# A change to a kernel

A Trainium2 kernel in raw Bass. Each change is traced through the code before it is run; then its result is given, and at the end why.

## The inputs

The reference program's inputs, by name, type and shape:

~~~text
x: float32 [64, 128, 256]
ctx_1024: float32 [64, 128, 256]
L0_xattn_Wq: float32 [256, 16]
L0_xattn_bq: float32 [16]
L0_xattn_Wout: float32 [256, 256]
L0_xattn_bout: float32 [256]
L0_ffn_w_gate: float32 [704, 256]
L0_ffn_w_up: float32 [704, 256]
L0_ffn_w_down: float32 [256, 704]
~~~

## The kernel

This version passes the check below. Parts that the changes do not touch are left out, as marked.

~~~python
import math
from contextlib import ExitStack
import concourse.bass as bass
from concourse import mybir
ALU = mybir.AluOpType
ACT = mybir.ActivationFunctionType
AX = mybir.AxisListType
F32 = mybir.dt.float32
F16 = mybir.dt.float16
BF16 = mybir.dt.bfloat16
U16 = mybir.dt.uint16
U32 = mybir.dt.uint32
P = 128
B, L, D = 64, 128, 256
DH = 16
HEADS = D // DH
FF = 704
K_TOP = 12
BLK = 16
NBX = D // BLK
NBH = FF // BLK
ROWS8 = L // HEADS
LN_EPS = 1e-5
KC = D // P
DCH = 2 * FF // P
LOCH = (FF + P - 1) // P
HALF = FF - (LOCH - 1) * P
UP = 1.0 + 2.0 ** -23
DOWN = 1.0 - 2.0 ** -23
SIXTH = UP / 6.0
TINY = 1e-12
# ... lines 32 to 34 left out
STICKY = 1.0 + 2.0 ** -9
ANCHOR_FLOOR = 1.6 * 512.0
ANCHOR_BIAS = math.sqrt(ANCHOR_FLOOR)
ANCHOR_SLOPE = math.sqrt(math.sqrt(1024.0) - ANCHOR_BIAS) / 1.95
TINY_FLOOR = 2.0 ** -100
X_SCALE = 2.0 ** 11
QT = 4
NQ = B // QT
AHEAD = 4
SLOT = P // QT
NO = NQ // 2
PAD = SLOT + DH
GU_CH = 2 * FF // P
SEGS = [(256 * c, 256 * min(2, GU_CH - c)) for c in range(0, GU_CH, 2)] + [(256 * GU_CH + FF * j, FF) for j in range(2)]
WCOLS = 256 * GU_CH + 2 * FF
N_GU = len(SEGS) - 2
W_FIRST = 2
NP = B // 2
IH = BLK // 2
RUN_H, RUN_X = 2 * NBH, 2 * NBX
K_H, K_HQ, K_XQ, K_W, K_R = 3, 3, 4, 4, 3
NS = 2 * (NBH + NBX)
SC0 = -2
DA = D + 1
FIRST, END = -4, NP + 4
A_BANK = (4, 6, 0, 1)
PICK_BANK = (2, 3, 5, 7)
N_PIECES = 4
def need(eng, sem, count):
    if not isinstance(count, int) or count > 0:
        eng.wait_ge(sem, count)
def high_half(ap):
    return ap.bitcast(U16).rearrange("p (n two) -> p n two", two=2)[:, :, 1]
def build(nc, x, ctx, wq, bq, wout, bout, w_gate, w_up, w_down, out):
    es = ExitStack()
    with es:
        def sb(name, shape, dt=F32):
            return es.enter_context(nc.sbuf_tensor(name, shape, dt))
        def sem(name):
            return es.enter_context(nc.semaphore(name))
        g_dram = nc.dram_tensor("g_scratch", [P, 2 * P], F32, kind="Internal").ap()
        w_dram = nc.dram_tensor("w_scratch", [P, 2 * P], F32, kind="Internal").ap()
        a_dram = nc.dram_tensor("a_scratch", [B * ROWS8, DA], F32, kind="Internal").ap()
        xs = sb("xs", [P, B, D])
        ident = sb("ident", [P, P])
        ident16 = sb("ident16", [P, P], F16)
# ... lines 81 to 111 left out
        a_rb = sb("a_rb", [P, 2, QT, 2, DH])
        wq_x = sb("wq_x", [P, KC, PAD])
        a_xT = sb("a_xT", [P, 2, 2 * QT, P])
        qT = sb("qT", [P, 2, P + 1])
# ... lines 116 to 136 left out
        sh = sb("sh", [P, 2, 2 * NS], BF16)
        sl = sb("sl", [P, 2, 2 * NS], F16)
        hb = sb("hb", [P, 2 * FF])
        y_h = sb("y_h", [P, 2 * FF])
# ... lines 141 to 146 left out
        attn = w_raw[:, 2 * FF:2 * FF + 4 * DA].rearrange("p (a t n) -> p a t n", a=2, t=2)
        xn = w_q[0][:, :].bitcast(F32)[:, 0:4 * D].rearrange("p (a n) -> p a n", a=2)
        y_x = w_raw[:, 2 * FF + 4 * DA + 2 * D:2 * FF + 4 * DA + 4 * D]
        a_xTf = a_xT[:, :, :, :].rearrange("p a c n -> p (a c n)")
        pick = w_raw[:, 0:4 * P].rearrange("p (j l) -> p j l", j=4)
        of = a_xTf[:, 4 * D:8 * D].rearrange("p (a n) -> p a n", a=4)
        sq_out = w_raw[:, 2 * FF + 4 * DA + 4 * D:2 * FF + 4 * DA + 6 * D].rearrange("p (t n) -> p t n", t=2)
        h_g = w_q[1][:, 0:2 * FF].bitcast(U16)
        z_y = w_raw[:, 2 * FF:4 * FF]
        z_c = w_q[1][:, 2 * FF:4 * FF].bitcast(U16)
        z_t = w_q[1][:, 4 * FF:6 * FF].bitcast(U16)
        ctx16 = ctx_sb[:, :, :, :].rearrange("p a t d -> p (a t d)").bitcast(F16)
        hq = ctx16[:, 0:8 * FF].rearrange("p (a t n) -> p a t n", a=2, t=2)
        xq = ctx16[:, 8 * FF:8 * FF + 8 * D].rearrange("p (a t w n) -> p a t w n", a=2, t=2, w=2)
        d_prod = ctx16[:, 4 * FF:8 * FF].bitcast(F32)
        hqT = sb("hqT", [P, 4, DCH, P], F16)
        xqT = a_xTf[:, 0:4 * D].bitcast(F16).rearrange("p (a c n) -> p a c n", a=2, n=P)
        a_cT = hqT[:, :, :, :].rearrange("p a c n -> p (a c n)").bitcast(F32)[:, 0:4 * QT * P].rearrange(
            "p (a c n) -> p a c n", a=2, n=P)
        ps = es.enter_context(nc.psum_tensor("ps", [P, 8, 512], F32))
        def bank(k):
            return ps[:, k, :]
        def bank16(k):
            return ps[:, k, :].bitcast(F16).rearrange("p (c n) -> p c n", n=P)
        s = {n: sem(n) for n in (
            "w_loaded", "d_loaded", "c_steps", "small_loaded", "late_loaded", "x_loaded0", "x_loaded1", "x_loaded2", "x_loaded3",
            "c_loaded0", "c_loaded1", "c_loaded2", "c_loaded3", "attn_loaded0", "attn_loaded1",
            "stored0", "stored1", "stored2", "stored3", "consts", "w_steps", "w_pool", "w_spread", "w_lo", "w_hi", "w_split", "root_set", "w_tr", "w_ev",
            "stats", "pool_a", "r_wide", "wq_sum", "r_ev", "wq_mid", "trx", "trc", "evx", "evc", "proj", "octet", "k_ev", "qk_ev", "v_tr", "v_ev",
            "q_bias", "g_done", "g_col", "g_ev", "g_io", "t_steps", "t_pe", "t_exp", "t_io", "a_io0", "a_io1", "a_io2", "a_io3", "m_sums", "pick_set", "picked",
            "x1_done", "sq_done", "pool_st", "xn_ready", "x_max", "sc_steps", "sh_done", "sl", "x_split", "yx_done", "x4_steps",
            "h_steps", "h_split", "yh_done", "h4_steps", "loh", "z_lo", "z_scale", "z_sh", "z_sl", "z_y", "z_split", "z_grid", "z_done", "z_out", "o_done",
            "hT0", "hT1", "hT2", "hT3", "xT0", "xT1", "gate_done", "gu_done", "sil_done", "d_done")}
        x_loaded = [s["x_loaded0"], s["x_loaded1"], s["x_loaded2"], s["x_loaded3"]]
        c_loaded = [s["c_loaded0"], s["c_loaded1"], s["c_loaded2"], s["c_loaded3"]]
        stored = [s["stored0"], s["stored1"], s["stored2"], s["stored3"]]
        a_io = [s["a_io0"], s["a_io1"], s["a_io2"], s["a_io3"]]
        hT = [s["hT0"], s["hT1"], s["hT2"], s["hT3"]]
        xT = [s["xT0"], s["xT1"]]
        attn_loaded = [s["attn_loaded0"], s["attn_loaded1"]]
        def gu_out(i):
            p = i % 2
            return ps[:, 3 * p:3 * p + 3, :].rearrange("p k n -> p (k n)")
        def chunks_of(w, g):
            o, n = SEGS[g]
            r = RUN_H if n == FF else RUN_X
            return w[:, o:o + n].rearrange("p (c ih r) -> p c ih r", ih=IH, r=r)
        def product(g):
            o, n = SEGS[g]
            return (hb if g < N_GU else d_prod)[:, FF * (g % 2):FF * (g % 2) + n]
        def runs_of(g):
            o, n = SEGS[g]
            r = RUN_H if n == FF else RUN_X
            return product(g).rearrange("p (ih c r) -> p c ih r", ih=IH, r=r)
        def scratch(w, g):
            o, n = SEGS[g]
            return w[:, FF * max(0, g - N_GU):FF * max(0, g - N_GU) + n]
        def turn(i):
            k = i - W_FIRST
            return k // 2 if k >= 0 and k % 2 == 0 and k // 2 < N_GU else None
        def seg_at(g):
            return 7 + K_W * g + (7 if g >= N_GU else 0)
        def scaled_at(g):
            return seg_at(g) + 1 if g <= N_GU else seg_at(g) - 2
        def finish_at(g):
            return seg_at(g) + (2 if g == N_GU else 1)
        def tile_of(w, t):
            return w.rearrange("p (ih t r) -> p t ih r", ih=IH, t=2)[:, t]
        def pair_ok(n):
            return 0 <= n < NP
        def tile_ok(i):
            return 0 <= i < B
        def scaled(st):
            h, x = pair_ok(st - 1), pair_ok(st + 2)
            if st == NP:
                return None
            return (0 if h else RUN_H, NS if x else RUN_H) if h or x else None
        FILLS = []
        for part in range(2):
            for kc in range(KC):
                FILLS.append(("gu", part, kc, 0))
                FILLS.append(("gu", part, kc, 1))
        for part in range(2):
            n = DCH if part == 0 else LOCH
            for c0 in range(0, n, 4):
                FILLS.append(("d", part, c0, min(4, n - c0)))
        EARLY, GU_FILLS = 4, 2 * 2 * KC
        def evacuate_weights(eng, fills):
            for f in fills:
                kind, part, a, b = FILLS[f]
                eng.wait_ge(s["w_tr"], f + 1)
                src = bank16(f % 4 if f < GU_FILLS else 6 + f % 2)
                if kind == "gu":
                    last = eng.activation(guT[part][:, a, b * FF:(b + 1) * FF].rearrange("p (ih c il) -> p c ih il", ih=IH, il=2),
                                          src.rearrange("p c n -> p (c n)")[:, b * (FF % P):b * (FF % P) + FF].rearrange(
                                              "p (c ih il) -> p c ih il", ih=IH, il=2), ACT.Copy)
                else:
                    flat = src.rearrange("p c n -> p (c n)")
                    whole = b - 1 if part == 1 and a + b == LOCH else b
                    dst = (dT_hi if part == 0 else dT_lo)[:, a:a + b, :].rearrange("p c n -> p (c n)")
                    if whole < b:
                        eng.activation(dst[0:HALF, whole * D:b * D], flat[0:HALF, whole * D:b * D], ACT.Copy)
                    last = eng.activation(dst[:, 0:whole * D], flat[:, 0:whole * D], ACT.Copy)
                last.then_inc(s["w_ev"], 1)
        block = es.enter_context(nc.Block())
        @block.sync
        def _(sp):
            def load_x(i):
                if i >= AHEAD:
                    sp.wait_ge(s["stats"], 2 * (i - AHEAD + 1))
                sp.dma_start(xs[:, QT * i:QT * (i + 1), :], x[QT * i:QT * (i + 1)].rearrange("b l d -> l b d")
                             ).then_inc(x_loaded[i % AHEAD], 16)
            def load_c(i):
                if i >= AHEAD:
                    sp.wait_ge(s["trc"], 2 * (i - AHEAD + 1))
                sp.dma_start(ctx_sb[:, i % AHEAD], ctx[QT * i:QT * (i + 1)].rearrange("b l d -> l b d")
                             ).then_inc(c_loaded[i % AHEAD], 16)
# ... lines 264 to 295 left out
            def load_attn(n):
                if n >= 4:
                    sp.wait_ge(s["x1_done"], n - 1)
                if n == 2 or n % (NP // 4) == 0:
                    sp.wait_ge(a_io[n // (NP // 4)], 16)
                for t in range(2):
                    row = (2 * n + t) * ROWS8 * DA
                    sp.dma_start(attn[:, n % 2, t, :], bass.AP(a_dram.tensor, row, [[0, HEADS], [DA, ROWS8], [1, DA]])
                                 ).then_inc(attn_loaded[n % 2], 16)
            def turn_h(i):
                if i // 2 == NP - 1:
                    sp.wait_ge(s["z_done"], i % 2 + 1)
                else:
                    if i // 2 >= NP - 3:
                        sp.wait_ge(s["z_lo"], i // 2 - NP + 4)
                    else:
                        sp.wait_ge(s["loh"], i + 1)
                    sp.wait_ge(s["h4_steps"], K_HQ * (i // 2 + 1))
                need(sp, s["d_done"], i - 3)
                sp.dma_start_transpose(hqT[:, i % 4, :, :], hq[:, (i // 2) % 2, i % 2, :]).then_inc(hT[i % 4], 16)
            def turn_x(n):
                sp.wait_ge(s["x4_steps"], K_XQ * (n + 1))
                need(sp, s["gu_done"], 2 * (n - 1))
                sp.dma_start_transpose(xqT[:, n % 2, :, :], xq[:, n % 2].rearrange("p t w n -> p (t w n)")).then_inc(xT[n % 2], 16)
            def store(q):
                sp.wait_ge(s["o_done"], q + 1)
                sp.dma_start(out[2 * q:2 * q + 2].rearrange("b l d -> l b d"), of[:, 2 * (q % 2):2 * (q % 2) + 2, :]
                             ).then_inc(stored[q % 2], 16)
            def store_last(t):
                sp.wait_ge(s["z_out"], t + 1)
                sp.dma_start(out[2 * NP - 2 + t], of[:, 2 * ((NP - 1) % 2) + t, :]).then_inc(stored[2 + t], 16)
            def store_attn(g):
                sp.wait_ge(s["t_steps"], 12 + g)
                sp.dma_start(a_dram[P * g:P * (g + 1), :], a_sb[:, g, :]).then_inc(a_io[g], 16)
            store_attn(0)
            store_attn(1)
            load_attn(2)
            store_attn(2)
            store_attn(3)
            load_attn(3)
            for st in range(FIRST, END):
                if pair_ok(st - 3) and st <= NP + 1:
                    turn_h(2 * st - 6)
                    turn_h(2 * st - 5)
                if pair_ok(st + 1):
                    turn_x(st + 1)
                if pair_ok(st - 4) and st < NP:
                    store(st - 4)
                if st == NP + 1:
                    store(NP - 4)
                    turn_h(2 * NP - 2)
                    store(NP - 3)
                    turn_h(2 * NP - 1)
                    store(NP - 2)
                    store_last(0)
                    store_last(1)
                if pair_ok(st + 6) and st + 6 >= 4:
                    load_attn(st + 6)
            sp.wait_ge(stored[0], 16 * (NP // 2))
            sp.wait_ge(stored[1], 16 * (NP // 2 - 1))
            for t in range(2):
                sp.wait_ge(stored[2 + t], 16)
        @block.gpsimd
        def _(pool):
            pool.memset(wq_sb[:], 0.0).then_inc(s["consts"], 1)
            pool.memset(bq_col[:], 0.0).then_inc(s["consts"], 1)
            pool.memset(ident[:], 0.0).then_inc(s["consts"], 1)
            pool.memset(ones[:], 1.0).then_inc(s["consts"], 1)
            pool.memset(neg_half[:], -0.5)
            pool.memset(neg_one[:], -1.0)
            pool.memset(dT_lo[:, LOCH - 1, :], 0.0)
            pool.memset(eps_sb[:], LN_EPS).then_inc(s["consts"], 1)
            pool.wait_ge(s["consts"], 5)
            pool.affine_select(out=ident[:], in_=ident[:], compare_op=ALU.not_equal, fill=1.0, base=0,
                               pattern=[[-1, P]], channel_multiplier=1).then_inc(s["consts"], 1)
            pool.wait_ge(s["consts"], 6)
            pool.tensor_copy(ident16[:], ident[:]).then_inc(s["consts"], 1)
            def w_lo(g):
                pool.wait_ge(s["w_hi"], g + 1)
                if g + 1 < N_GU:
                    pool.wait_ge(s["w_steps"], finish_at(g + 1) + 3)
                pool.tensor_tensor(chunks_of(w_q[1], g), runs_of(g), chunks_of(w_q[0], g), ALU.subtract
                                   ).then_inc(s["w_lo"], 1)
            def rstd_a(i):
                p = i % 2
                pool.wait_ge(s["stats"], 2 * (i + 1))
                nm = neg_mean[:, QT * i:QT * (i + 1)]
                pool.tensor_tensor(nm, a_mv[:, p, :, 0], neg_one[:, :], ALU.mult)
                pool.tensor_tensor(a_ve[:, p], a_mv[:, p, :, 1], eps_sb[:, :], ALU.add).then_inc(s["pool_a"], 1)
                pool.wait_ge(s["pool_a"], 2 * i + 1)
                pool.tensor_tensor(a_r[:, p], a_ve[:, p], neg_half[:, :], ALU.pow).then_inc(s["pool_a"], 1)
                pool.wait_ge(s["pool_a"], 2 * i + 2)
                need(pool, s["octet"], i // 2 - 1)
                pool.tensor_copy(a_rb[:, (i // 2) % 2, :, i % 2, :], a_r[:, p].unsqueeze(2).broadcast_to([P, QT, DH])
                                 ).then_inc(s["r_wide"], 1)
# ... lines 391 to 406 left out
            def last_low_scales(t):
                pool.wait_ge(s["z_scale"], 2 * t + 1)
                pool.wait_ge(s["z_sh"], t + 1)
                pool.wait_ge(s["z_lo"], 1)
                cols, two = slice(t * RUN_H, (t + 1) * RUN_H), "p (b two) -> p b two"
                pool.tensor_tensor(sl[:, 0, cols].rearrange(two, two=2),
                                   bm[:, 1, t * NBH:(t + 1) * NBH].unsqueeze(2).broadcast_to([P, NBH, 2]),
                                   sh[:, 0, cols].rearrange(two, two=2), ALU.subtract).then_inc(s["z_sl"], 1)
            def low_h(j):
                pool.wait_ge(s["h4_steps"], K_HQ * (j + 1))
                pool.wait_ge(s["sl"], j + 1 - SC0 + 1)
                for t in range(2):
                    need(pool, hT[2 * (j % 2) + t], 16 * (j // 2))
                for t in range(2):
                    pool.tensor_tensor(
                        hq[:, j % 2, t, FF:2 * FF].rearrange("p (ih r) -> p ih r", ih=IH),
                        h_g.bitcast(F16).rearrange("p (ih t r) -> p t ih r", ih=IH, t=2)[:, t],
                        sl[:, (j + 1) % 2, t * RUN_H:(t + 1) * RUN_H].unsqueeze(1).broadcast_to([P, IH, RUN_H]),
                        ALU.mult).then_inc(s["loh"], 1)
            def low_scales(st):
                if scaled(st):
                    n0, n1 = scaled(st)
                    m = st - SC0
                    pool.wait_ge(s["sc_steps"], 2 * m + 1)
                    need(pool, s["sl"], m)
                    pool.wait_ge(s["sh_done"], m + 1)
                    need(pool, s["x4_steps"], K_XQ * min(st + 1, NP))
                    need(pool, s["loh"], 2 * (st - 2))
                    two = "p (b two) -> p b two"
                    pool.tensor_tensor(sl[:, st % 2, 2 * n0:2 * n1].rearrange(two, two=2),
                                       bm[:, 1, n0:n1].unsqueeze(2).broadcast_to([P, n1 - n0, 2]),
                                       sh[:, st % 2, 2 * n0:2 * n1].rearrange(two, two=2), ALU.subtract).then_inc(s["sl"], 1)
            for st in range(FIRST, END):
                if st == NP:
                    low_scales(NP - 1)
                if 2 <= st < NP:
                    pool.wait_ge(s["yh_done"], st - 1)
                    pool.wait_ge(s["yx_done"], min(st + 2, NP))
                    low_scales(st - 1)
                if pair_ok(st - 3) and st < NP:
# ... lines 447 to 453 left out
                if st != 0 and pair_ok(n):
                    pool.wait_ge(s["sq_done"], n + 1)
                    need(pool, s["xn_ready"], n - 1)
                    pool.tensor_scalar(s_ve[:, n % 2], s_sq[:, n % 2], 1.0 / D, LN_EPS, ALU.mult, ALU.add).then_inc(s["pool_st"], 1)
                    pool.wait_ge(s["pool_st"], K_R * n + 1)
                    pool.tensor_tensor(s_r[:, n % 2], s_ve[:, n % 2], neg_half[:, 0:2], ALU.pow).then_inc(s["pool_st"], 1)
                    pool.wait_ge(s["pool_st"], K_R * n + 2)
                    pool.tensor_tensor(s_nmr[:, n % 2], s_nm[:, n % 2], s_r[:, n % 2], ALU.mult).then_inc(s["pool_st"], 1)
                if st == 0:
                    low_scales(st)
                n = st + 5
                if pair_ok(n) and n >= 2:
                    pool.wait_ge(attn_loaded[n % 2], 32 * (n // 2))
                    if n == 2:
                        pool.wait_ge(s["x1_done"], 2)
                    if st >= 1:
                        pool.wait_ge(s["x4_steps"], K_XQ * (st + 1) + 2)
                    else:
                        need(pool, s["yx_done"], n - 2)
# ... lines 473 to 475 left out
                    pool.tensor_tensor(s_nm[:, n % 2], neg_mean[:, 2 * n:2 * n + 2], attn[:, n % 2, :, D], ALU.add
                                       ).then_inc(s["x1_done"], 1)
        @block.scalar
        def _(act):
            def w_hi(g):
                act.wait_ge(s["w_steps"], finish_at(g) + 3)
                act.activation(chunks_of(w_q[0], g), runs_of(g), ACT.Copy).then_inc(s["w_hi"], 1)
            def split(t, c, y, done, at, unit):
                top = high_half(y).bitcast(BF16)
                act.activation(c.bitcast(BF16), top, ACT.Square, scale=ANCHOR_SLOPE * unit).then_inc(done, 1)
                act.activation(t.bitcast(F16), top, ACT.Copy, scale=STICKY * unit).then_inc(done, 1)
                act.wait_ge(done, at + 1)
                act.activation(c.bitcast(BF16), c.bitcast(BF16), ACT.Square, bias=root[:, 0:1]).then_inc(done, 1)
            def w_split(g):
                n = SEGS[g][1]
                act.wait_ge(s["w_steps"], scaled_at(g))
                if g == 0:
                    act.wait_ge(s["root_set"], 1)
                split(scratch(h_t, g), scratch(h_c, g), scratch(y_h, g), s["w_split"], 3 * g, 1.0)
            def evac_x(i, u):
                act.wait_ge(s["trx"], 2 * i + u + 1)
                need(act, s["proj"], i - 1)
                act.activation(a_xT[:, i % 2, QT * u:QT * (u + 1), :].rearrange("p c n -> p (c n)"), bank(u), ACT.Copy
                               ).then_inc(s["evx"], 1)
            def evac_c(i, u):
                act.wait_ge(s["trc"], 2 * i + u + 1)
                need(act, s["proj"], i - 1)
                act.activation(a_cT[:, i % 2, QT * u:QT * (u + 1), :].rearrange("p c n -> p (c n)"), bank(2 + u), ACT.Copy
                               ).then_inc(s["evc"], 1)
            def keep_v(g):
                act.wait_ge(s["v_tr"], g + 1)
                n = NO // 2
                for e in range(2):
                    last = act.activation(
                        v_all[:, :].rearrange("p (o e t d) -> p e o t d", e=2, t=QT, d=DH)[:, e, n * g:n * (g + 1)],
                        bank(6 - g).rearrange("p (o t e d) -> p e o t d", t=QT, e=2, d=DH)[:, e], ACT.Copy)
                last.then_inc(s["v_ev"], 1)
            for i in range(NQ):
# ... lines 514 to 520 left out
            act.wait_ge(s["g_done"], NO)
            act.activation(g_bias[:, :], bank(7)[:, P:P + 1], ACT.Copy).then_inc(s["g_col"], 1)
            act.wait_ge(s["g_col"], 1)
            act.activation(g2[:, :], bank(7)[:, 0:P], ACT.Identity, bias=g_bias[:, 0:1]).then_inc(s["g_ev"], 1)
# ... lines 525 to 534 left out
            def silu(i):
                act.wait_ge(s["gate_done"], i + 1)
                act.activation(sil[:, i % 2, :], gu_out(i)[:, 0:FF], ACT.Silu, scale=inv_gu[:, 0:1]).then_inc(s["sil_done"], 1)
            def last_split(t):
# ... lines 539 to 541 left out
                act.activation(sh[:, 0, cols].rearrange(two, two=2),
                               bm[:, 1, t * NBH:(t + 1) * NBH].unsqueeze(2).broadcast_to([P, NBH, 2]), ACT.Copy).then_inc(s["z_sh"], 1)
                act.wait_ge(s["z_y"], t + 1)
                top = tile_of(high_half(z_y).bitcast(BF16), t)
                c, tt = tile_of(z_c, t), tile_of(z_t, t)
                act.activation(c.bitcast(BF16), top, ACT.Square, scale=ANCHOR_SLOPE * X_SCALE).then_inc(s["z_split"], 1)
                act.activation(tt.bitcast(F16), top, ACT.Copy, scale=STICKY * X_SCALE).then_inc(s["z_split"], 1)
                act.wait_ge(s["z_split"], 3 * t + 1)
                act.activation(c.bitcast(BF16), c.bitcast(BF16), ACT.Square, bias=root[:, 0:1]).then_inc(s["z_split"], 1)
            def normalise_x(e):
                if pair_ok(e):
                    act.wait_ge(s["pool_st"], K_R * (e + 1))
                    need(act, s["yx_done"], e - 1)
                    for t in range(2):
                        last = act.activation(xn[:, e % 2, t * D:(t + 1) * D], xs[:, 2 * e + t, :], ACT.Identity,
                                              scale=s_r[:, e % 2, t:t + 1], bias=s_nmr[:, e % 2, t:t + 1])
                    last.then_inc(s["xn_ready"], 1)
            def square_x(b):
                if pair_ok(b):
                    act.wait_ge(s["x1_done"], b + 1)
                    need(act, s["pool_st"], K_R * (b - 2) + 1)
                    need(act, s["sq_done"], b)
                    for t in range(2):
                        last = act.activation(sq_out[:, t, :], xs[:, 2 * b + t, :], ACT.Square, bias=s_nm[:, b % 2, t:t + 1],
                                              accum_out=s_sq[:, b % 2, t:t + 1])
                    last.then_inc(s["sq_done"], 1)
            def scale_high(st):
                if scaled(st):
                    n0, n1 = scaled(st)
                    act.wait_ge(s["sc_steps"], 2 * (st - SC0) + 1)
                    need(act, s["sl"], st - SC0 - 1)
                    need(act, s["h4_steps"], K_HQ * (st - 2))
                    need(act, s["x4_steps"], K_XQ * min(st + 1, NP))
                    act.activation(sh[:, st % 2, 2 * n0:2 * n1].rearrange("p (b two) -> p b two", two=2),
                                   bm[:, 1, n0:n1].unsqueeze(2).broadcast_to([P, n1 - n0, 2]), ACT.Copy
                                   ).then_inc(s["sh_done"], 1)
            def split_x(n):
                if pair_ok(n):
                    act.wait_ge(s["yx_done"], n + 1)
                    need(act, s["x4_steps"], K_XQ * n)
                    split(x_t[:, :], x_c[:, :], y_x, s["x_split"], 3 * n, X_SCALE)
            def split_h(j):
                act.wait_ge(s["yh_done"], j + 1)
                need(act, s["h4_steps"], K_HQ * (j - 1) + 2)
                split(h_t[:, :], h_c[:, :], y_h[:, :], s["h_split"], 3 * j, X_SCALE)
            for st in range(FIRST, END):
                j, n = st - 1, st + 2
                if st < 0:
                    scale_high(st)
                    split_x(n)
                    normalise_x(st + 3)
                    square_x(st + 4)
                    if st >= -2:
                        evacuate_weights(act, range(GU_FILLS + 2 + st, GU_FILLS + 3 + st))
                elif st == 0:
                    silu(0)
                    normalise_x(st + 3)
                    square_x(st + 4)
                    scale_high(st)
                    silu(1)
                    split_x(n)
                    evacuate_weights(act, range(GU_FILLS + 2, GU_FILLS + 3))
                elif st < NP:
                    square_x(st + 4)
                    scale_high(st)
                    silu(2 * st)
                    if st == 1:
                        evacuate_weights(act, range(GU_FILLS + 3, GU_FILLS + 4))
                    normalise_x(st + 3)
                    silu(2 * st + 1)
                    split_h(j)
                    split_x(n)
                    if st == 1:
                        evacuate_weights(act, range(GU_FILLS + 4, len(FILLS)))
                elif st == NP:
                    last_split(0)
                    last_split(1)
        @block.tensor
        def _(pe):
            pe.wait_ge(s["consts"], 7)
            def turn_c(i, u):
                if u == 0:
                    pe.wait_ge(c_loaded[i % AHEAD], 16 * (i // AHEAD + 1))
                need(pe, s["evc"], 2 * (i - 1) + u + 1)
                for t in range(2):
                    for c in range(KC):
                        last = pe.transpose(bank(2 + u)[:, (2 * t + c) * P:(2 * t + c + 1) * P],
                                            ctx_sb[:, i % AHEAD, 2 * u + t, c * P:(c + 1) * P], ident[:, :])
                last.then_inc(s["trc"], 1)
            def turn_x(i, u):
                if u == 0:
                    pe.wait_ge(x_loaded[i % AHEAD], 16 * (i // AHEAD + 1))
                need(pe, s["evx"], 2 * (i - 1) + u + 1)
                for t in range(2):
                    for c in range(KC):
                        last = pe.transpose(bank(u)[:, (2 * t + c) * P:(2 * t + c + 1) * P],
                                            xs[:, QT * i + 2 * u + t, c * P:(c + 1) * P], ident[:, :])
                last.then_inc(s["trx"], 1)
            def project(i):
# ... lines 641 to 644 left out
                for dst, src, w, moved in ((bank(6), a_cT, wq_sb, s["evc"]), (bank(4 + o % 2), a_xT, wq_x, s["evx"])):
                    pe.wait_ge(moved, 2 * (i + 1))
                    for c in range(KC):
                        for t in range(QT):
                            last = pe.matmul(dst[SLOT * t:SLOT * (t + 1), 0:P], w[:, c, DH * (1 - e):DH * (1 - e) + SLOT],
                                             src[:, i % 2, KC * t + c, :], start=(e == 0 and c == 0), stop=(e == 1 and c == KC - 1),
                                             tile_position=(0, SLOT * t))
                last.then_inc(s["proj"], 1)
# ... lines 653 to 659 left out
            def spread_largest(part, dst):
                pe.wait_ge(s["w_steps"], 2 + part * (seg_at(N_GU - 1) + K_W))
                pe.matmul(dst, w_max[:, part:part + 1].broadcast_to([P, P]), ident[:, :], start=True, stop=True
                          ).then_inc(s["w_spread"], 1)
            def correlate(o):
                if o == 0:
                    pe.wait_ge(s["w_pool"], 1)
                pe.wait_ge(s["qk_ev"], o + 1)
                if o == 0:
                    pe.wait_ge(s["q_bias"], 1)
                pe.matmul(bank(7)[:, 0:P + 1], kT[:, o, :], qT[:, o % 2, :], start=(o == 0), stop=(o == NO - 1)
                          ).then_inc(s["g_done"], 1)
            def turn_v(g):
                n = NO // 2
                for o in range(n):
                    last = pe.transpose(bank(6 - g)[:, P * o:P * (o + 1)], kT[:, n * g + o, :], ident[:, :])
                last.then_inc(s["v_tr"], 1)
# ... lines 677 to 701 left out
            def transpose_weights(f):
                kind, part, a, b = FILLS[f]
                need(pe, s["w_ev"], f - 3 if f < GU_FILLS else f - 1)
                dst = bank16(f % 4 if f < GU_FILLS else 6 + f % 2)
                if kind == "gu":
                    chunks = range(0, FF // P + 1) if b == 0 else range(FF // P, GU_CH)
                    for k, c in enumerate(chunks):
                        last = pe.transpose(dst[:, k, :], w_q[part][:, 256 * c + P * a:256 * c + P * (a + 1)], ident16[:, :])
                else:
                    for k in range(b):
                        for dc in range(2):
                            c = a + k
                            o = 256 * GU_CH + FF * dc
                            if part == 0 and c == LOCH - 1:
                                pieces = [(0, FF - HALF, HALF), (HALF, 0, P - HALF)]
                            elif part == 0 and c >= LOCH:
                                pieces = [(0, c * P - FF, P)]
                            elif c == LOCH - 1:
                                pieces = [(0, FF - HALF, HALF)]
                            else:
                                pieces = [(0, c * P, P)]
                            for at, col, m in pieces:
                                last = pe.transpose(dst[at:at + m, 2 * k + dc, :],
                                                    w_q[part][:, o + col:o + col + m], ident16[:, :])
                last.then_inc(s["w_tr"], 1)
            for f in range(EARLY):
# ... lines 728 to 754 left out
                    pe.wait_ge(s["pick_set"], 2)
                    for j in range(4):
                        pe.matmul(bank(PICK_BANK[j])[:, 0:DA], pick[:, j, :], a_sb[:, 0, :], start=True, stop=True).then_inc(s["picked"], 1)
            def gu_bank(i, k):
                n0, n1 = 512 * k, min(512 * (k + 1), 2 * FF)
                dst = gu_out(i)[:, n0:n1]
                xt = xqT[:, (i // 2) % 2, 4 * (i % 2):4 * (i % 2) + 4, :]
                for c in range(KC):
                    pe.matmul(dst, xt[:, c, :], guT[0][:, c, n0:n1], start=(c == 0), stop=False)
                    pe.matmul(dst, xt[:, c, :], guT[1][:, c, n0:n1], start=False, stop=False)
                    last = pe.matmul(dst, xt[:, KC + c, :], guT[0][:, c, n0:n1], start=False, stop=(c == KC - 1))
                return last
            def down(j):
                dst = bank(6 + j % 2)[:, 0:D]
                pe.wait_ge(hT[j % 4], 16 * (j // 4 + 1))
                need(pe, s["o_done"], j // 2)
                for c in range(DCH):
                    last = pe.matmul(dst, hqT[:, j % 4, c, :], dT_hi[:, c, :], start=(c == 0), stop=(c == DCH - 1))
                    if c < LOCH:
                        pe.matmul(dst, hqT[:, j % 4, c, :], dT_lo[:, c, :], start=False, stop=False)
                last.then_inc(s["d_done"], 1)
            pe.wait_ge(s["t_steps"], 15)
            pe.wait_ge(s["w_ev"], GU_FILLS)
            pe.wait_ge(s["x1_done"], 2)
            pe.wait_ge(s["w_lo"], len(SEGS))
            for f in range(GU_FILLS, GU_FILLS + 2):
                transpose_weights(f)
            for _ in range(28):
                pe.matmul(bank(4)[:, 0:P], ones[:, :], ident[:, :], start=True, stop=True)
            def gate_and_up(i):
                pe.wait_ge(xT[(i // 2) % 2], 16 * (i // 4 + 1))
                need(pe, s["h_steps"], K_H * ((i - 2) // 2) + 1 + i % 2 if i >= 2 else 0)
                gu_bank(i, 0)
                gu_bank(i, 1).then_inc(s["gate_done"], 1)
                gu_bank(i, 2).then_inc(s["gu_done"], 1)
            for n in range(NP + 4):
                if tile_ok(2 * n - 7):
                    down(2 * n - 7)
                if pair_ok(n):
                    gate_and_up(2 * n)
                    if n == 1:
                        transpose_weights(GU_FILLS + 3)
                    gate_and_up(2 * n + 1)
                if n < 2:
                    transpose_weights(GU_FILLS + 2 + 2 * n)
                if n == 3:
                    pe.wait_ge(s["w_ev"], len(FILLS))
                if tile_ok(2 * n - 6):
                    down(2 * n - 6)
        @block.vector
        def _(dve):
            ws, n_gu = s["w_steps"], 256 * GU_CH // BLK
            def offset(c, t):
                return dve.tensor_tensor(t.bitcast(F16), c.bitcast(BF16), t.bitcast(F16), ALU.subtract)
            def grid(c, t):
                return dve.tensor_tensor(c.bitcast(F16), c.bitcast(BF16), t.bitcast(F16), ALU.subtract)
            def cols_of(g):
                return (slice(0, n_gu), 0) if g < N_GU else (slice(n_gu, WCOLS // BLK), 1)
            def w_segment(g):
                o, n = SEGS[g]
                nb, b0 = n // BLK, o // BLK
                at = seg_at(g)
                shape = [P, IH, nb, 2]
                runs = "p (ih b il) -> p ih b il"
                y = scratch(y_h, g)
                need(dve, s["w_split"], 3 * min(g, N_GU))
# ... lines 821 to 844 left out
            def stats_a(i):
                dve.wait_ge(x_loaded[i % AHEAD], 16 * (i // AHEAD + 1))
                need(dve, s["pool_a"], 2 * (i - 1))
                for t in range(QT):
                    last = dve.bn_stats(a_bst[:, i % 2, t, :], xs[:, QT * i + t, :])
                last.then_inc(s["stats"], 1)
                dve.wait_ge(s["stats"], 2 * i + 1)
                for t in range(QT):
                    last = dve.bn_aggr(a_mv[:, i % 2, t, :], a_bst[:, i % 2, t, :])
                last.then_inc(s["stats"], 1)
            def evac_qk(o):
                dve.wait_ge(s["octet"], o + 1)
                need(dve, s["g_done"], o - 1)
                out = bank(4 + o % 2)
                dve.tensor_scalar(kT[:, o, :], bank(6)[:, 0:P], bq_col[:, 0:1], None, ALU.add).then_inc(s["k_ev"], 1)
                dve.tensor_copy(qT[:, o % 2, 0:P], out[:, P:2 * P]).then_inc(s["r_ev"], 1)
                dve.wait_ge(s["r_ev"], o + 1)
                dve.tensor_tensor(qT[:, o % 2, 0:P], out[:, 0:P], qT[:, o % 2, 0:P], ALU.mult).then_inc(s["qk_ev"], 1)
            def w_prepare(part):
                cols = cols_of(part * N_GU)[0]
                at = part * (seg_at(N_GU - 1) + K_W)
                dve.wait_ge(s["d_loaded"] if part else s["w_loaded"], 16 if part else 16 * N_PIECES)
                dve.tensor_reduce(w_bm[:, cols], w_raw[:, BLK * cols.start:BLK * cols.stop].rearrange("p (b i) -> p b i", i=BLK),
                                  AX.X, ALU.max, apply_absolute_value=True).then_inc(ws, 1)
                dve.wait_ge(ws, at + 1)
                dve.tensor_reduce(w_max[:, part:part + 1], w_bm[:, cols], AX.X, ALU.max).then_inc(ws, 1)
                dve.tensor_scalar(w_s[:, cols], w_bm[:, cols], SIXTH, TINY, ALU.mult, ALU.max).then_inc(ws, 1)
                dve.wait_ge(ws, at + 3)
                dve.reciprocal(w_rs[:, cols], w_s[:, cols]).then_inc(ws, 1)
            def w_largest(part, src):
                dve.wait_ge(s["w_spread"], part + 1)
                dve.tensor_reduce(w_pow[:, part:part + 1], src, AX.X, ALU.max).then_inc(s["w_pool"], 1)
            def w_scales(part):
                one = slice(part, part + 1)
                at = part * (seg_at(N_GU - 1) + K_W)
                dve.wait_ge(s["w_pool"], part + 1)
                dve.tensor_scalar(w_pow[:, one].bitcast(U32), w_pow[:, one].bitcast(U32), 0x7F800000, None, ALU.bitwise_and
                                  ).then_inc(ws, 1)
                dve.wait_ge(ws, at + 5)
                dve.tensor_scalar(w_inv[:, one], w_pow[:, one], 2.0 ** -50, 2.0 ** -13, ALU.max, ALU.mult).then_inc(ws, 1)
                dve.wait_ge(ws, at + 6)
                dve.reciprocal(w_fac[:, one], w_inv[:, one]).then_inc(ws, 1)
# ... lines 887 to 964 left out
            for g in range(4):
                dve.wait_ge(s["t_pe"], 4 + g)
                dve.tensor_tensor(a_sb[:, g, :], bank(A_BANK[g])[:, 0:DA], bout_bc[:, :], ALU.add).then_inc(ts, 1)
                if g < 2:
# ... lines 969 to 972 left out
                    dve.tensor_tensor(x1, x1, part[:, :, 0:D], ALU.add)
                    dve.tensor_tensor(s_nm[:, g, :], neg_mean[:, 2 * g:2 * g + 2], part[:, :, D], ALU.add).then_inc(s["x1_done"], 1)
            dve.tensor_scalar(inv_out[:, :], w_inv[:, 1:2], h_tmp[:, 1:2], None, ALU.mult).then_inc(cs, 1)
            dve.wait_ge(cs, 5)
            hs, sc, h4, x4 = s["h_steps"], s["sc_steps"], s["h4_steps"], s["x4_steps"]
            runs = "p (ih b il) -> p ih b il"
            def gate_up(i):
                dve.wait_ge(s["sil_done"], i + 1)
                dve.wait_ge(s["gu_done"], i + 1)
                if i >= 2:
                    dve.wait_ge(s["yh_done"], i // 2)
                h_v = hb[:, :].rearrange("p (ih t r) -> p t ih r", ih=IH, t=2)[:, i % 2]
                split = "p (ih r) -> p ih r"
                dve.scalar_tensor_tensor(out=h_v, in0=gu_out(i)[:, FF:2 * FF].rearrange(split, ih=IH), scalar=h_in[:, 0:1],
                                         in1=sil[:, i % 2, :].rearrange(split, ih=IH), op0=ALU.mult, op1=ALU.mult
                                         ).then_inc(hs, 1)
            def times_runs(dst, q, scale, n):
                return dve.tensor_tensor(dst.rearrange("p t (ih r) -> p ih t r", ih=IH),
                                         q.bitcast(F16).rearrange("p (ih t r) -> p ih t r", ih=IH, t=2),
                                         scale.rearrange("p (t r) -> p t r", t=2).unsqueeze(1).broadcast_to([P, IH, 2, n]), ALU.mult)
            def last_scale(t):
                cols = slice(t * NBH, (t + 1) * NBH)
                dve.wait_ge(hs, K_H * (NP - 1) + 1 + t)
                dve.wait_ge(sc, 2 * (NP - SC0))
                dve.wait_ge(s["sl"], NP - SC0)
                dve.tensor_reduce(bm[:, 0, cols], tile_of(hb[:, :], t).rearrange("p ih (b il) -> p b ih il", il=2), AX.XY,
                                  ALU.max, apply_absolute_value=True).then_inc(s["z_grid"], 1)
                dve.wait_ge(s["z_grid"], t + 1)
                dve.scalar_tensor_tensor(out=bm[:, 1, cols], in0=bm[:, 0, cols], scalar=SIXTH * X_SCALE, in1=tiny[:, cols],
                                         op0=ALU.mult, op1=ALU.max).then_inc(s["z_scale"], 1)
                dve.wait_ge(s["z_scale"], 2 * t + 1)
                dve.reciprocal(bm[:, 2, cols], bm[:, 1, cols]).then_inc(s["z_scale"], 1)
            def last_y(t):
                dve.wait_ge(s["z_scale"], 2 * t + 2)
                dve.tensor_tensor(tile_of(z_y, t).rearrange("p ih (b il) -> p ih b il", il=2),
                                  tile_of(hb[:, :], t).rearrange("p ih (b il) -> p ih b il", il=2),
                                  bm[:, 2, t * NBH:(t + 1) * NBH].unsqueeze(1).unsqueeze(3).broadcast_to([P, IH, NBH, 2]), ALU.mult
                                  ).then_inc(s["z_y"], 1)
            def last_grid(t):
# ... lines 1012 to 1018 left out
                dst = hq[:, (NP - 1) % 2, t]
                for part, scale in ((0, sh), (1, sl)):
                    if part:
                        dve.wait_ge(s["z_sl"], t + 1)
# ... lines 1023 to 1025 left out
            def offset_h(p):
                dve.wait_ge(s["h_split"], 3 * (p + 1))
                offset(h_c[:, :], h_t[:, :]).then_inc(h4, 1)
            def grid_h(p):
                dve.wait_ge(h4, K_HQ * p + 1)
                need(dve, s["loh"], 2 * min(p, NP - 3))
                if p == NP - 2:
                    dve.wait_ge(s["z_lo"], 1)
                dve.tensor_tensor(h_g.bitcast(F16), h_c[:, :].bitcast(BF16), h_t[:, :].bitcast(F16), ALU.subtract).then_inc(h4, 1)
            def high_h(p):
                dve.wait_ge(h4, K_HQ * p + 2)
                for t in range(2):
                    need(dve, hT[2 * (p % 2) + t], 16 * (p // 2))
                times_runs(hq[:, p % 2, :, 0:FF], h_g, sh[:, (p + 1) % 2, 0:2 * RUN_H], RUN_H).then_inc(h4, 1)
            def low_h(p):
                dve.wait_ge(s["sl"], p + 2 - SC0)
                times_runs(hq[:, p % 2, :, FF:2 * FF], h_g, sl[:, (p + 1) % 2, 0:2 * RUN_H], RUN_H).then_inc(s["z_lo"], 1)
            def residual(q):
                dve.wait_ge(s["d_done"], 2 * q + 2)
                need(dve, stored[q % 2], 16 * (q // 2))
                dve.scalar_tensor_tensor(out=of[:, 2 * (q % 2):2 * (q % 2) + 2, :], in0=ps[:, 6:8, 0:D], scalar=inv_out[:, 0:1],
                                         in1=xs[:, 2 * q:2 * q + 2, :], op0=ALU.mult, op1=ALU.add).then_inc(s["o_done"], 1)
            def residual_last(t):
                dve.wait_ge(s["d_done"], 2 * NP - 1 + t)
                dve.wait_ge(stored[(NP - 1) % 2], 16 * ((NP - 1) // 2))
                dve.scalar_tensor_tensor(out=of[:, 2 * ((NP - 1) % 2) + t, :], in0=bank(6 + t)[:, 0:D], scalar=inv_out[:, 0:1],
                                         in1=xs[:, 2 * NP - 2 + t, :], op0=ALU.mult, op1=ALU.add).then_inc(s["z_out"], 1)
            def offset_x(xa):
                dve.wait_ge(s["x_split"], 3 * (xa + 1))
                offset(x_c[:, :], x_t[:, :]).then_inc(x4, 1)
            def grid_x(xa):
                dve.wait_ge(x4, K_XQ * xa + 1)
                grid(x_c[:, :], x_t[:, :]).then_inc(x4, 1)
            def products_x(xa):
                dve.wait_ge(x4, K_XQ * xa + 2)
                need(dve, xT[xa % 2], 16 * (xa // 2))
                dve.wait_ge(s["sl"], xa - 1 - SC0)
                times_runs(xq[:, xa % 2, :, 0, :], x_c[:, :], sh[:, xa % 2, 2 * RUN_H:2 * NS], RUN_X).then_inc(x4, 1)
                times_runs(xq[:, xa % 2, :, 1, :], x_c[:, :], sl[:, xa % 2, 2 * RUN_H:2 * NS], RUN_X).then_inc(x4, 1)
            def scaling_x(xb):
                need(dve, s["x_split"], 3 * xb)
                dve.tensor_tensor(y_x.rearrange(runs, ih=IH, il=2),
                                  xn[:, xb % 2, :].rearrange("p (b ih il) -> p ih b il", ih=IH, il=2),
                                  bm[:, 2, RUN_H:NS].unsqueeze(1).unsqueeze(3).broadcast_to([P, IH, 2 * NBX, 2]), ALU.mult
                                  ).then_inc(s["yx_done"], 1)
            def scaling_h(j):
                need(dve, s["h_split"], 3 * j)
                dve.tensor_tensor(y_h[:, :].rearrange(runs, ih=IH, il=2), hb[:, :].rearrange(runs, ih=IH, il=2),
                                  bm[:, 2, 0:RUN_H].unsqueeze(1).unsqueeze(3).broadcast_to([P, IH, 2 * NBH, 2]), ALU.mult
                                  ).then_inc(s["yh_done"], 1)
            def largest_h(j):
                dve.wait_ge(hs, K_H * j + 2)
                dve.tensor_reduce(bm[:, 0, 0:RUN_H], hb[:, :].rearrange("p (ih b il) -> p b ih il", ih=IH, il=2), AX.XY,
                                  ALU.max, apply_absolute_value=True).then_inc(hs, 1)
            def scales(st):
                if scaled(st):
                    n0, n1 = scaled(st)
                    m = st - SC0
                    need(dve, hs, K_H * st)
                    need(dve, s["x_max"], min(st + 3, NP))
                    need(dve, s["sh_done"], m)
                    need(dve, s["sl"], m)
                    dve.scalar_tensor_tensor(out=bm[:, 1, n0:n1], in0=bm[:, 0, n0:n1], scalar=SIXTH * X_SCALE, in1=tiny[:, n0:n1],
                                             op0=ALU.mult, op1=ALU.max).then_inc(sc, 1)
            def inverses(st):
                if scaled(st):
                    n0, n1 = scaled(st)
                    m = st - SC0
                    dve.wait_ge(sc, 2 * m + 1)
                    dve.reciprocal(bm[:, 2, n0:n1], bm[:, 1, n0:n1]).then_inc(sc, 1)
            def largest_x(n):
                if pair_ok(n):
                    dve.wait_ge(s["xn_ready"], n + 1)
                    dve.tensor_reduce(bm[:, 0, RUN_H:NS], xn[:, n % 2, :].rearrange("p (b i) -> p b i", i=BLK), AX.X, ALU.max,
                                      apply_absolute_value=True).then_inc(s["x_max"], 1)
            for st in range(FIRST, END):
                j, p, xa, xb = st - 1, st - 2, st + 1, st + 2
                if st <= 0 and pair_ok(xa):
                    offset_x(xa)
                    grid_x(xa)
                    products_x(xa)
                if st <= 0:
                    largest_x(xb)
                if pair_ok(j) and st < NP:
                    gate_up(2 * j)
                    gate_up(2 * j + 1)
                    largest_h(j)
                if st < NP:
                    if pair_ok(p):
                        offset_h(p)
                    scales(st)
                    if pair_ok(p):
                        grid_h(p)
                    if st >= 1 and pair_ok(xa):
                        offset_x(xa)
                    if pair_ok(p) and st < NP - 1:
                        high_h(p)
                    if st >= 1 and pair_ok(xa):
                        grid_x(xa)
                    if pair_ok(st - 4):
                        residual(st - 4)
                    inverses(st)
                    if st >= 1 and pair_ok(xa):
                        products_x(xa)
                    if scaled(st):
                        dve.wait_ge(sc, 2 * (st - SC0) + 2)
                    if pair_ok(j):
                        scaling_h(j)
                    if st == NP - 1:
                        high_h(p)
                        low_h(p)
                    if pair_ok(xb):
                        scaling_x(xb)
                    if st >= 0:
# ... lines 1140 to 1158 left out
_INS = ['x', 'ctx_1024', 'L0_xattn_Wq', 'L0_xattn_bq', 'L0_xattn_Wout', 'L0_xattn_bout', 'L0_ffn_w_gate',
        'L0_ffn_w_up', 'L0_ffn_w_down']
def kernel(**inputs):
# ... lines 1162 to 1167 left out
    for name in _INS:
        a = _np.ascontiguousarray(inputs[name])
        arrays[f"in_{name}_dram"] = a
        args.append(nc.dram_tensor(f"in_{name}_dram", a.shape, _mybir.dt.from_np(a.dtype), kind="ExternalInput").ap())
    args.append(nc.dram_tensor("out_0_dram", (B, L, D), _mybir.dt.float32, kind="ExternalOutput").ap())
# ... lines 1173 to 1176 left out
~~~

## The check

Each version is built for the chip and then run in the instruction-level simulator with its race detector on. The run must end, and the outputs must be finite and agree with the reference within bounds. A version can fail by a data race, a semaphore race, a deadlock, NaN or inf, wrong values, a read of memory that it has not written, or a refusal by the build. The simulator fills memory that was never written with NaN and refuses most reads of bytes that still belong to an earlier tile.

## Change 1, to the kernel above

~~~diff
--- before.py
+++ after.py
@@ -174,7 +174,7 @@
             "stored0", "stored1", "stored2", "stored3", "consts", "w_steps", "w_pool", "w_spread", "w_lo", "w_hi", "w_split", "root_set", "w_tr", "w_ev",
             "stats", "pool_a", "r_wide", "wq_sum", "r_ev", "wq_mid", "trx", "trc", "evx", "evc", "proj", "octet", "k_ev", "qk_ev", "v_tr", "v_ev",
             "q_bias", "g_done", "g_col", "g_ev", "g_io", "t_steps", "t_pe", "t_exp", "t_io", "a_io0", "a_io1", "a_io2", "a_io3", "m_sums", "pick_set", "picked",
-            "x1_done", "sq_done", "pool_st", "xn_ready", "x_max", "sc_steps", "sh_done", "sl", "x_split", "yx_done", "x4_steps",
+            "x1_done", "sq_done", "pool_st", "xn_ready", "x_max", "sc_steps", "sh_done", "sl", "x_split", "x_turned", "x_moved", "yx_done", "x4_steps",
             "h_steps", "h_split", "yh_done", "h4_steps", "loh", "z_lo", "z_scale", "z_sh", "z_sl", "z_y", "z_split", "z_grid", "z_done", "z_out", "o_done",
             "hT0", "hT1", "hT2", "hT3", "xT0", "xT1", "gate_done", "gu_done", "sil_done", "d_done")}
         x_loaded = [s["x_loaded0"], s["x_loaded1"], s["x_loaded2"], s["x_loaded3"]]
@@ -337,7 +337,7 @@
                 if pair_ok(st - 3) and st <= NP + 1:
                     turn_h(2 * st - 6)
                     turn_h(2 * st - 5)
-                if pair_ok(st + 1):
+                if pair_ok(st + 1) and st >= 0:
                     turn_x(st + 1)
                 if pair_ok(st - 4) and st < NP:
                     store(st - 4)
@@ -591,6 +591,11 @@
                     split_x(n)
                     normalise_x(st + 3)
                     square_x(st + 4)
+                    if st == -2:
+                        for t in range(2):
+                            act.wait_ge(s["x_turned"], t + 1)
+                            act.activation(xqT[:, 0, 4 * t:4 * t + 4, :].rearrange("p c n -> p (c n)"),
+                                           bank16(3 + 2 * t)[:, 0:2 * KC, :].rearrange("p c n -> p (c n)"), ACT.Copy).then_inc(s["x_moved"], 1)
                     if st >= -2:
                         evacuate_weights(act, range(GU_FILLS + 2 + st, GU_FILLS + 3 + st))
                 elif st == 0:
@@ -782,11 +787,20 @@
             for _ in range(28):
                 pe.matmul(bank(4)[:, 0:P], ones[:, :], ident[:, :], start=True, stop=True)
             def gate_and_up(i):
-                pe.wait_ge(xT[(i // 2) % 2], 16 * (i // 4 + 1))
+                if i < 2:
+                    pe.wait_ge(s["x_moved"], i + 1)
+                else:
+                    pe.wait_ge(xT[(i // 2) % 2], 16 * (i // 4 + (i // 2) % 2))
                 need(pe, s["h_steps"], K_H * ((i - 2) // 2) + 1 + i % 2 if i >= 2 else 0)
                 gu_bank(i, 0)
                 gu_bank(i, 1).then_inc(s["gate_done"], 1)
                 gu_bank(i, 2).then_inc(s["gu_done"], 1)
+            pe.wait_ge(s["x4_steps"], K_XQ)
+            for t in range(2):
+                for c in range(2 * KC):
+                    w, k = c // KC, c % KC
+                    last = pe.transpose(bank16(3 + 2 * t)[:, c, :], xq[:, 0, t, w, P * k:P * (k + 1)], ident16[:, :])
+                last.then_inc(s["x_turned"], 1)
             for n in range(NP + 4):
                 if tile_ok(2 * n - 7):
                     down(2 * n - 7)
@@ -1058,7 +1072,9 @@
                 grid(x_c[:, :], x_t[:, :]).then_inc(x4, 1)
             def products_x(xa):
                 dve.wait_ge(x4, K_XQ * xa + 2)
-                need(dve, xT[xa % 2], 16 * (xa // 2))
+                if xa % 2 == 0 and xa > 0:
+                    dve.wait_ge(s["x_moved"], 2)
+                need(dve, xT[xa % 2], 16 * (xa // 2 - 1 + xa % 2))
                 dve.wait_ge(s["sl"], xa - 1 - SC0)
                 times_runs(xq[:, xa % 2, :, 0, :], x_c[:, :], sh[:, xa % 2, 2 * RUN_H:2 * NS], RUN_X).then_inc(x4, 1)
                 times_runs(xq[:, xa % 2, :, 1, :], x_c[:, :], sl[:, xa % 2, 2 * RUN_H:2 * NS], RUN_X).then_inc(x4, 1)
~~~

### Trace

1. The hunks, in order.
- Semaphore list: adds `x_turned` and `x_moved`.
- SP loop: `turn_x(st + 1)` only for `st >= 0`, so the DMA transpose of pair 0 is dropped. Touches `xqT[:, 0]`, `xq[:, 0]`, `xT0`, and the waits on `x4_steps` and `gu_done`.
- ScalarE at `st == -2`: two Copy activations from `bank16(3)` and `bank16(5)`, chunks 0:4, into `xqT[:, 0, 0:4]` and `xqT[:, 0, 4:8]`. Waits on `x_turned`, increments `x_moved`.
- `gate_and_up`: tiles 0 and 1 wait on `x_moved`; the `xT` count becomes `16 * (i // 4 + (i // 2) % 2)`.
- PE: after `x4_steps >= 4`, eight fp16 transposes of `xq[:, 0, t, w, ...]` into banks 3 and 5.
- `products_x`: even `xa > 0` waits `x_moved >= 2`; the `xT` count becomes `16 * (xa // 2 - 1 + xa % 2)`.

2. What goes with `turn_x(0)`? Its waits were `x4_steps >= 4` and `need(gu_done, -2)`, which is empty. PE takes over the first. The next SP DMA, `load_attn(5)` at `st = -1`, has its own `x1_done >= 4`. `turn_x(1)` at `st = 0` waits `x4_steps >= 8` itself. `xT0` now counts pairs 2, 4, …, 30, which is 15 increments; `xT1` counts pairs 1, 3, …, 31.

3. The PE count, with pair `n = i // 2`. Even `n` needs `16 * n/2`; odd `n` needs `16 * (n+1)/2`.
- `i = 2, 3`: `xT1 >= 16 * (0 + 1) = 16`, pair 1.
- `i = 4, 5`: `xT0 >= 16`, pair 2, now the first.
- `i = 6`: `xT1 >= 32`, pair 3.
- `i = 32`: `xT0 >= 128`, pair 16, the eighth.
- `i = 60`: `xT0 >= 240`, the fifteenth and last.
- `i = 62`: `xT1 >= 256`, the sixteenth.
Each names its own pair's DMA.

4. The DVE count must cover the reader of `xq[:, xa % 2]` from pair `xa - 2`.
- `xa = 0`: −16, skipped. `xa = 1`: 0, skipped.
- `xa = 2`: 0, skipped. The reader of pair 0 is now PE, and `x_moved >= 2` follows `x_turned >= 2`, attached to the last transpose. The Trainium skill, "TensorE: Matmul & The Clock Gate", states that matmuls start and finish in program order, so all eight reads are done.
- `xa = 3`: `xT1 >= 16`, pair 1. `xa = 4`: `xT0 >= 16`, pair 2. `xa = 30`: 224, pair 28, the fourteenth. `xa = 31`: 240, pair 29.
Can two DMAs on one `xT` be in flight? `turn_x(n)` waits `x4_steps >= 4(n+1)`, whose increments in `products_x(n)` follow the wait for pair `n - 2`. They cannot.

5. Layout and legality. The DMA took `xq[:, 0]` as `(t w n)`, 1024 fp16 columns, into 8 chunks, so chunk = `4t + 2w + k`. `gu_bank` reads `xt[:, c]` as high and `xt[:, KC + c]` as low, in agreement. The new code has `w, k = c // 2, c % 2` and lands in chunk `4t + c = 4t + 2w + k`. Each output is 128 fp16 at byte 256·c, 1024 bytes of a 2 KiB bank. The Trainium skill, "PSUM — Partial Sum Buffer", states that a transpose writes its input dtype, overwrites, and places 2-byte elements correctly for aligned even unit-step runs; these qualify. ScalarE may read PSUM in any dtype, and its output is SBUF. Slices `[:, 0:4, :]` of width 128 merge to 512 contiguous columns on both sides. `ident16` is written before `consts` reaches 7, which PE waits for.

6. Is `xq[:, 0]` written before the transposes? `offset_x(0)`, `grid_x(0)` and two `times_runs` give four increments at DVE `st = -1`; 4 is reached only when all have completed.

7. Earlier users of banks 3 and 5. `PICK_BANK = (2, 3, 5, 7)`, and `part` in the `g < 2` branch is defined on left-out lines. PE waits `x1_done >= 2` first, and the same line already precedes the writes to bank 7. Independently, `x4_steps >= 4` comes from DVE instructions placed after that branch, in a chain through `xn_ready`, `pool_st`, `sq_done` and `x1_done`. Fills `f < 8` use banks `f % 4`, so bank 3 serves fills 3 and 7; `pe.wait_ge(s["w_ev"], GU_FILLS)` closes them. The 28 filler matmuls write bank 4, and fills 8 and 9 use banks 6 and 7: no shared bank.

8. Later users of banks 3 and 5. `gu_out(0)` is banks 0 to 2, which the second copy (bank 5) does not touch. `gu_out(1)` is banks 3 to 5. Could its matmuls hit a copy still reading? `gate_and_up(1)` waits `x_moved >= 2`, so both copies have completed. Could the bank 5 transposes collide with the bank 3 copy? They are different banks. Each `gu_bank` begins with `start=(c == 0)`, so stale written-bits play no part.

9. The ScalarE write to `xqT[:, 0]`, which aliases the first 2048 bytes of `a_xT`. Earlier accesses are `evac_x` writes and `project` reads. `project` precedes the transposes on PE and waits on `evx`; `x_turned` therefore follows both. `of` starts at column `4 * D` and is disjoint. The next writer is `turn_x(2)`, behind `gu_done >= 2` and behind `products_x(2)` with `x_moved >= 2`. Tile 0 reads chunks 0:4 after `x_moved >= 1` while the second copy writes chunks 4:8, a separate range.

10. Can the new ScalarE waits close a cycle? They sit at `st = -2` after `scale_high(-2)`, `split_x(0)`, `normalise_x(1)` and `square_x(2)`. PE needs `x4_steps >= 4`:
- `offset_x(0)` needs `x_split >= 3`, from `split_x(0)`, already issued.
- `products_x(0)` needs `sl >= 0 - 1 + 2 = 1`, that is `low_scales(-2)`, which needs `sc_steps >= 1` and `sh_done >= 1`, both from `st = -2`.
- DVE at `st = -2` runs `largest_x(0)` (`xn_ready >= 1`, ScalarE `st = -3`), `scales`, `inverses` and `scaling_x(0)`.
The Pool call of `low_scales(-2)` is on left-out lines. Passing counts place it before `low_scales(0)`, whose `sl >= 2` needs it. The printed Pool work at steps up to −2 waits on `sq_done`, its own `pool_st`, `xn_ready`, `attn_loaded`, `x1_done >= 2` and `yx_done >= n - 2`. With `n = st + 5 = 3` at `st = -2`, that is `yx_done >= 1`, from `scaling_x(0)`. `square_x(2)` needs `x1_done >= 3`, from Pool `st = -3`. None of these needs ScalarE `st = -1`.

11. PE before the transposes: `transpose_weights(8)` needs `w_ev >= 7` and `(9)` needs `w_ev >= 8`, both met before the loop. Evacuation of fill 8 now follows the copies and needs `w_tr >= 9`, already issued. PE next needs `w_ev >= 9` for fill 10 after `gate_and_up(1)`, and ScalarE reaches it straight after `x_moved` hits 2. `w_lo >= len(SEGS)` and `t_steps >= 15` come in part from left-out lines; fill 8's evacuation, the very next ScalarE instruction in the old order, stood behind the same PE waits, so moving the dependence one instruction earlier crosses no increment.

12. DVE's `x_moved >= 2` at `st = 1` needs only ScalarE `st = -2`; for later even `xa` the value stays 2 and no further increment exists.

13. No fault was found. Counts, layout and bank use all close on printed lines. The riskiest new access is the gate matmul of tile 1 into banks 3 and 5 against the ScalarE copies, closed by `pe.wait_ge(s["x_moved"], i + 1)`. The least visible point is the place of `low_scales(-2)` on Pool. The version is expected to pass.

Verdict before the run: it passes the check (chance of passing: 85 in 100).

### Result

The version passed the check. It also gave the right result on a Trainium2 chip.

## Why change 1 passed

A near version failed with a data race:

~~~text
PsumBankConflict: PSUM bank conflict (core 0): Activation READ(ps) and the earlier PE WRITE(ps) both use PSUM bank 3, partitions 0-31, and nothing orders them: the earlier instruction is PE instruction #689 and engine Activation is only synchronized with PE instructions through #685.
Prior Instruction I-3746 :  PE Matmult out=[dt.float16@ps_set+3968:[[8192, 128], [1, 128]]] in=[dt.float16@ident16_set:[[128, 128], [1, 128]], dt.float16@ctx_sb_set+6528:[[8192, 128], [1, 128]]] start_tensor_calc=True stop_tensor_calc=True is_transpose=True tile_size=(128, 128) tile_position=(0, 0)  update:S[x_turned]++1
[cut]
~~~

From that version to this one:

~~~diff
--- before.py
+++ after.py
@@ -596,5 +596,5 @@
                             act.wait_ge(s["x_turned"], t + 1)
                             act.activation(xqT[:, 0, 4 * t:4 * t + 4, :].rearrange("p c n -> p (c n)"),
-                                           bank16(3)[:, 4 * t:4 * t + 4, :].rearrange("p c n -> p (c n)"), ACT.Copy).then_inc(s["x_moved"], 1)
+                                           bank16(3 + 2 * t)[:, 0:2 * KC, :].rearrange("p c n -> p (c n)"), ACT.Copy).then_inc(s["x_moved"], 1)
                     if st >= -2:
                         evacuate_weights(act, range(GU_FILLS + 2 + st, GU_FILLS + 3 + st))
@@ -800,5 +800,5 @@
                 for c in range(2 * KC):
                     w, k = c // KC, c % KC
-                    last = pe.transpose(bank16(3)[:, 2 * KC * t + c, :], xq[:, 0, t, w, P * k:P * (k + 1)], ident16[:, :])
+                    last = pe.transpose(bank16(3 + 2 * t)[:, c, :], xq[:, 0, t, w, P * k:P * (k + 1)], ident16[:, :])
                 last.then_inc(s["x_turned"], 1)
             for n in range(NP + 4):
~~~

The most fragile place is the hand-over through PSUM between the new PE transposes and the two ScalarE copies. The copy for tile `t` waits only `act.wait_ge(s["x_turned"], t + 1)`, so the first copy may run while PE still issues the four transposes of tile 1. The deciding rule is in the Trainium skill, "PSUM — Partial Sum Buffer": two engines on one bank × quadrant collide even at different addresses, while different banks do not. `bank16(3 + 2 * t)` keeps the version right: tile 0 uses bank 3 and tile 1 uses bank 5.

The near version packed both tiles into `bank16(3)`, chunks 0:4 and 4:8. These are disjoint bytes of one bank. Its message names an Activation read and a PE write in bank 3, partitions 0-31. ScalarE is synchronized through PE #685 and the write is #689, four transposes later. The output offset 3968 is 3 × 1024 + 7 × 128 in fp16 elements, so it is bank 3, chunk 7, the last transpose of tile 1, which carries `S[x_turned]++1`. The reader is likely the `t = 0` copy, which waits for count 1 only. Message and skill page agree.

The later writes of `gu_out(1)` into banks 3 to 5 are held by `pe.wait_ge(s["x_moved"], i + 1)`.

The trace in hindsight. Step 8 decided it: "Could the bank 5 transposes collide with the bank 3 copy? They are different banks", the very point on which the near version failed. Step 13 named the gate matmul of tile 1 as riskiest and passed over this pair. The counts of steps 3 and 4 recompute as written (`xT0` 240 at `i = 60`, `xT1` 256 at `i = 62`, 224 at `xa = 30`). Steps 7 (`part`), 10 (place of `low_scales(-2)`) and 11 (`w_lo`, `t_steps`) rested on left-out lines. The run ended with no race reported, which settles the deadlock doubt and the earlier use of banks 3 and 5 for the check.

To carry over. When PE writes PSUM in stages and ScalarE starts copying after the first stage's semaphore count, check by bank, not by column range, that the stage being read and the stage still being written lie in different banks or quadrants.
